# A change to a kernel

A Trainium2 kernel in raw Bass. Each change is traced through the code before it is run; then its result is given, and at the end why.

## The inputs

The reference program's inputs, by name, type and shape:

~~~text
L0_attn_u: float32 [2, 4096, 256]
L0_attn_pre_norm_w: float32 [256]
L0_attn_in_proj_w: float32 [768, 256]
L0_attn_short_w: float32 [768, 1, 3]
L0_attn_short_b: float32 [768]
L0_attn_log_poles: float32 [256, 16, 1]
L0_attn_residues: float32 [256, 16]
L0_attn_D_skip: float32 [256]
L0_attn_out_proj_w: float32 [256, 256]
L0_attn_post_norm_w: float32 [256]
L0_attn_l1_w: float32 [672, 256]
L0_attn_l2_w: float32 [672, 256]
L0_attn_l3_w: float32 [256, 672]
L0_ffn_W1: float32 [1024, 256]
L0_ffn_b1: float32 [1024]
L0_ffn_W2: float32 [256, 1024]
L0_ffn_b2: float32 [256]
L0_ffn_scale: float32 []
~~~

## The kernel

This version passes the check below. Parts that the changes do not touch are left out, as marked.

~~~python
from contextlib import ExitStack
import concourse.bass as bass
from concourse import mybir
ALU = mybir.AluOpType
ACT = mybir.ActivationFunctionType
F32 = mybir.dt.float32
F32R = mybir.dt.float32r
P = 128
B, L, D = 2, 4096, 256
TOKENS = B * L
KB = D // P
STATES = 16
TAPS = 3
ZB = 3 * D // P
# ... lines 15 to 18 left out
FULL, REST = FF // P, FF % P
FB = FULL + 1
H = 1024
HB = H // P
EPS_LN, EPS_RMS = 1e-5, 1e-6
TA = 512
CA = TA // P
UA = TOKENS // TA
# ... lines 27 to 30 left out
QUAD = 4
TOEPS_EARLY = 2
TC = 256
CC = TC // P
UC = TOKENS // TC
UCB = UC // B
LORA = 4
def valid(n, units):
    return 0 <= n < units
def wait(eng, sem, value):
    if value > 0:
        eng.wait_ge(sem, value)
# ... lines 43 to 49 left out
def build(nc, x, pre_w, in_w, short_w, short_b, lp_chan, lp_group, lp_flat, res_chan, res_group,
          d_skip, out_w, post_w, l1_w, l2_w, l3_w, w1, b1, w2, b2, scale, out):
    x2_dram = nc.dram_tensor("x2_scratch", (P, KB, TOKENS), F32, kind="Internal").ap()
    taps_dram = nc.dram_tensor("taps_scratch", (D, 2 * CH), F32, kind="Internal").ap()
    toep_dram = nc.dram_tensor("toep_scratch", (GROUPS - TOEPS_EARLY, P, GC, CH), F32, kind="Internal").ap()
    lora_dram = nc.dram_tensor("lora_scratch", (4 * LORA, D), F32, kind="Internal").ap()
    with ExitStack() as whole:
        def sb(ctx, name, shape, dt=F32):
            return ctx.enter_context(nc.sbuf_tensor(name, shape, dt))
        def ps(ctx, name, shape):
            return ctx.enter_context(nc.psum_tensor(name, shape, F32))
        def sem(ctx, name):
            return ctx.enter_context(nc.semaphore(name))
        ident = sb(whole, "ident", [P, P])
        neg_half = sb(whole, "neg_half", [P, 2, CA])
# ... lines 65 to 73 left out
        wout = [sb(whole, f"wout_{s}", [P, KB, D], F32R) for s in "hl"]
        wl1 = [sb(whole, f"wl1_{s}", [P, KB, FULL * P], F32R) for s in "hl"]
        wl2 = [sb(whole, f"wl2_{s}", [P, KB, FULL * P], F32R) for s in "hl"]
        wrest = [sb(whole, f"wrest_{s}", [P, KB, 2 * REST], F32R) for s in "hl"]
        wl3 = [sb(whole, f"wl3_{s}", [P, FULL, D], F32R) for s in "hl"]
        wstack = sb(whole, "wstack", [3 * REST, D], F32R)
        with ExitStack() as early:
# ... lines 81 to 86 left out
            own = sb(early, "own", [P, 2, KB * B, BC])
            own_high = sb(early, "own_high", [P, 2, KB * B, BC])
            later = sb(early, "later", [P, 2, KB * B, BC])
            x2_out = [sem(early, f"x2_out{i}") for i in range(2)]
# ... lines 91 to 95 left out
            phase_a(nc, whole, sb, ps, sem, locals())
            phase_b(nc, sb, ps, sem, locals())
        phase_c(nc, sb, ps, sem, locals())
def phase_a(nc, whole, sb, ps, sem, v):
    ident, neg_half, seq = v["ident"], v["neg_half"], v["seq"]
    norm_scale, norm_shift = v["norm_scale"], v["norm_shift"]
    x2_dram, taps_dram = v["x2_dram"], v["taps_dram"]
# ... lines 103 to 109 stand in the diff
        win = sb(ctx, "win", [P, KB, 3 * D])
        win_r = [win_high, sb(ctx, "win_l", [P, KB, 3 * D], F32R)]
        pre = sb(ctx, "pre", [P, KB])
        sw = sb(ctx, "sw", [P, ZB, TAPS])
        sbias = sb(ctx, "sbias", [P, ZB])
        lpc = sb(ctx, "lpc", [P, KB, STATES])
        rc = sb(ctx, "rc", [P, KB, STATES])
        dsk = sb(ctx, "dsk", [P, KB])
        back = sb(ctx, "back", [P, CH])
# ... lines 119 to 125 stand in the diff
        apart = sb(ctx, "apart", [P, CA])
        apart2 = sb(ctx, "apart2", [P, CA])
        spread_sum = sb(ctx, "spread_sum", [P, CA])
# ... lines 129 to 159 stand in the diff
            if n is None:
                return range(FIRST_POWERS)
            if not 0 <= n <= LAST_POWERS:
                return range(0)
            at = FIRST_POWERS + 2 * (2 * n + i // 3)
            return range(at, min(at + 2, KB * STATES))
        def matrices_at(u):
            steps_left, count = UA - LAST_POWERS - 3, GROUPS - TOEPS_EARLY
            i = u - LAST_POWERS - 3
            return range(TOEPS_EARLY + i * count // steps_left, TOEPS_EARLY + (i + 1) * count // steps_left)
# ... lines 170 to 176 stand in the diff
            def load_rows(u):
                if u >= XBUFS:
                    sp.wait_ge(S["zn_done"], rows_done(u - XBUFS))
                    sp.wait_ge(S["zn_first"], ROWS_HERE)
                sp.dma_start(xa[:, u % XBUFS], x_rows[u]).then_inc(x_in[u % XBUFS], 16)
            load_rows(0)
            for k in range(KB):
                sp.dma_start(win[:, k], v["in_w"][k * P:(k + 1) * P]).then_inc(win_in[k], 16)
            load_rows(1)
            for dst, src in ((sw, v["short_w"]), (sbias, v["short_b"]), (dsk, v["d_skip"])):
                sp.dma_start(dst[:], src).then_inc(small_in, 16)
            for u in range(2, XBUFS + 1):
                load_rows(u)
            for u in range(UA):
                if u + XBUFS + 1 < UA:
                    load_rows(u + XBUFS + 1)
# ... lines 193 to 201 left out
                if u > LAST_POWERS + 2:
                    for g in matrices_at(u):
                        sp.dma_start(v["toep_dram"][g - TOEPS_EARLY], toeplitz_rows(taps_dram, g)
                                     ).then_inc(v["toep_written"], 16)
                if u == LAST_POWERS + 1:
                    sp.wait_ge(S["taps_ready"], KB + 1)
                    sp.dma_start(taps_dram.rearrange("(p k) t -> p k t", k=KB), taps[:]
# ... lines 209 to 222 stand in the diff
            nc.gpsimd.affine_select(ident[:], ident[:], [[-1, P]], ALU.is_equal, 0.0, base=0,
                                    channel_multiplier=1).then_inc(S["consts"], 1)
            def scan_consts():
                own, own_high, later = v["own"], v["own_high"], v["later"]
                nc.gpsimd.iota(v["to_end"][:], [[0, 1]], base=CH - 1, channel_multiplier=-1,
                               allow_small_or_imprecise_dtypes=True).then_inc(v["bconst"], 1)
                nc.gpsimd.iota(v["ahead"][:], [[-1, CH]], base=CH, channel_multiplier=0,
# ... lines 230 to 237 left out
                for t, base in zip(rows, (0, -P // 2)):
                    nc.gpsimd.affine_select(t, t, [[-pair_rows, 2], [-STATES, KB], [0, B * BC]], ALU.is_ge, 0.0,
                                            base=base, channel_multiplier=1).then_inc(v["bconst"], 1)
                pool.wait_ge(v["bconst"], 8)
                for t, base in zip(rows, (0, P // 2)):
                    nc.gpsimd.affine_select(t, t, [[pair_rows, 2], [STATES, KB], [0, B * BC]], ALU.is_ge, 0.0,
# ... lines 244 to 246 left out
                nc.gpsimd.tensor_tensor(own[:], own[:], own_high[:], ALU.add).then_inc(v["bconst"], 1)
                pool.wait_ge(v["bconst"], 11)
                nc.gpsimd.memset(own[:, :, :, BC - 1:], 0.0).then_inc(v["bconst"], 1)
            def row_scales(u):
                cols = slice(u * CA, (u + 1) * CA)
                even, odd = stats[:, u % 2, :, 1:3], stats[:, u % 2, :, 4:6]
                done = CHAIN * u
                pool.wait_ge(S["bn_done"], CA * (u + 1))
                nc.gpsimd.tensor_tensor(apart[:], stats[:, u % 2, :, 1], stats[:, u % 2, :, 4], ALU.subtract
                                        ).then_inc(S["chain"], 1)
                nc.gpsimd.tensor_tensor(both[:], even, odd, ALU.add).then_inc(S["chain"], 1)
                pool.wait_ge(S["chain"], done + 1)
                nc.gpsimd.tensor_scalar(apart[:], apart[:], (D / 4.0) ** 0.5, None, ALU.mult
                                        ).then_inc(S["chain"], 1)
                pool.wait_ge(S["chain"], done + 2)
                nc.gpsimd.tensor_scalar(minus[:], both[:, :, 0], -0.5, None, ALU.mult).then_inc(S["chain"], 1)
                pool.wait_ge(S["chain"], done + 3)
                nc.gpsimd.tensor_tensor(apart2[:], apart[:], apart[:], ALU.mult).then_inc(S["chain"], 1)
                pool.wait_ge(S["chain"], done + 5)
                nc.gpsimd.tensor_tensor(spread_sum[:], apart2[:], both[:, :, 1], ALU.add
                                        ).then_inc(S["chain"], 1)
                pool.wait_ge(S["chain"], done + 6)
                nc.gpsimd.tensor_scalar(arg[:, 0], spread_sum[:], 1.0 / D, EPS_LN, ALU.mult, ALU.add
                                        ).then_inc(S["chain"], 1)
                nc.gpsimd.tensor_scalar(arg[:, 1], spread_sum[:], (1.0 + EPS_RMS) / D, EPS_RMS * EPS_LN,
                                        ALU.mult, ALU.add).then_inc(S["chain"], 1)
                pool.wait_ge(S["chain"], done + 8)
                nc.gpsimd.tensor_tensor(norm_scale[:, :, cols], arg[:], neg_half[:], ALU.pow
                                        ).then_inc(S["chain"], 1)
                pool.wait_ge(S["chain"], done + 9)
# ... lines 277 to 305 stand in the diff
            act.dma_start(lpc[:], v["lp_chan"]).then_inc(lpc_in, 16)
            act.dma_start(rc[:], v["res_chan"]).then_inc(rc_in, 16)
            act.dma_start(pre[:], v["pre_w"]).then_inc(pre_in, 16)
            act.wait_ge(S["consts"], 2)
            nc.scalar.activation(warm[:], neg_half[:, 0, 0:1], ACT.Exp)
            act.wait_ge(lpc_in, 16)
            def powers(steps):
                for i in steps:
                    wait(act, S["tap_sum"], i - POWERS + 1)
                    s, kb = divmod(i, KB)
                    nc.scalar.activation(pole_pow[:, i % POWERS], back[:], ACT.Exp,
                                         scale=lpc[:, kb, s:s + 1]).then_inc(S["tap_exp"], 1)
            def norm_rows(u, chunks):
                act.wait_ge(x_in[u % XBUFS], 16 * (u // XBUFS + 1))
                act.wait_ge(S["root_done"], 2 * u + 1)
                wait(act, S["zt_done"], KB * (u - 1))
                for c in chunks:
                    col = u * CA + c
                    nc.scalar.activation(zn[:, u % 2, c], xa[:, u % XBUFS, c], ACT.Identity,
                                         scale=norm_scale[:, 1, col:col + 1],
                                         bias=norm_shift[:, 1, col:col + 1]).then_inc(S["zn_done"], 1)
# ... lines 327 to 351 stand in the diff
                act.wait_ge(win_in[k], 16)
                nc.scalar.activation(win_r[0][:, k], win[:, k], ACT.Copy, scale=pre[:, k:k + 1]
                                     ).then_inc(S["win_high_done"], 1)
            powers(powers_at(None)[8:])
            norm_rows(0, range(CA - ROWS_HERE))
            for b in range(KB):
                turned_high(0, b)
            norm_rows(1, range(CA))
            act.wait_ge(small_in, 16 * 3)
            for n in range(UA + 2):
                for i in range(ZB):
                    if valid(n, UA):
                        first_tap(n, i)
                    if i in (0, 3) and valid(n + 1, UA):
                        turned_high(n + 1, i // 3)
                    if i in (1, 3) and valid(n - 1, UA):
                        gate_rows(n - 1, i // 2)
                    if i >= 2 and valid(n + 2, UA):
# ... lines 370 to 372 left out
                if n == LAST_POWERS + 3:
                    act.wait_ge(v["poles_in"], 48)
                    act.wait_ge(v["bconst"], 2)
                    nc.scalar.activation(v["collect_first"][:], v["lpb_first"][:, 0:QUAD * P], ACT.Exp,
                                         scale=v["to_end"][:, 0:1]).then_inc(v["collect_early"], 1)
        @block.vector
        def _(dve):
            nc.vector.memset(taps[:], 0.0).then_inc(S["taps_ready"], 1)
            def measure(u, c):
                if c == 0:
                    dve.wait_ge(x_in[u % XBUFS], 16 * (u // XBUFS + 1))
                    wait(dve, S["chain"], CHAIN * (u - 2) + 2)
                nc.vector.bn_stats(stats[:, u % 2, c], xa[:, u % XBUFS, c]).then_inc(S["bn_done"], 1)
            def long_taps(steps):
                dve.wait_ge(S["taps_ready"], 1)
                for i in steps:
# ... lines 389 to 391 left out
                    nc.vector.scalar_tensor_tensor(taps[:, kb, 0:CH], pole_pow[:, i % POWERS],
                                                   rc[:, kb, s:s + 1], taps[:, kb, 0:CH],
                                                   ALU.mult, ALU.add).then_inc(S["tap_sum"], 1)
            def skip_tap():
                dve.wait_ge(S["tap_sum"], KB * STATES)
                for k in range(KB):
                    nc.vector.tensor_tensor(taps[:, k, CH - 1:CH], taps[:, k, CH - 1:CH],
# ... lines 399 to 411 stand in the diff
            for c in range(CA):
                measure(0, c)
            dve.wait_ge(rc_in, 16)
            long_taps(powers_at(None)[:8])
            for c in range(CA):
                measure(1, c)
            dve.wait_ge(S["root_done"], 1)
            for c in range(CA - ROWS_HERE, CA):
                norm_here(c)
            dve.wait_ge(pre_in, 16)
            for k in range(KB):
                dve.wait_ge(S["win_high_done"], k + 1)
                nc.vector.scalar_tensor_tensor(win_r[1][:, k], win[:, k], pre[:, k:k + 1],
                                               win_r[0][:, k].bitcast(F32), ALU.mult, ALU.subtract
                                               ).then_inc(S["win_low_done"], 1)
            for b in range(KB):
                turned_low(0, b)
            long_taps(powers_at(None)[8:])
            for c in range(CA):
                measure(2, c)
            dve.wait_ge(small_in, 16 * 3)
            for n in range(UA + 2):
# ... lines 434 to 439 stand in the diff
                    if i in (0, 3):
                        if valid(n + 1, UA):
                            turned_low(n + 1, i // 3)
                    elif valid(n + 3, UA):
# ... lines 444 to 450 stand in the diff
                    skip_tap()
        @block.tensor
        def _(pe):
            pe.wait_ge(S["consts"], 6)
            def turn_rows(u, b):
                pe.wait_ge(S["zn_done"], rows_done(u))
                pe.wait_ge(S["zn_first"], ROWS_HERE)
                if u > 0:
                    pe.wait_ge(S["zl_done"], KB * u + b)
                for c in range(CA):
                    mm = nc.tensor.transpose(turned_bank(u, b)[:, c * P:(c + 1) * P], zn[:, u % 2, c, b * P:(b + 1) * P], ident[:])
# ... lines 462 to 472 stand in the diff
                wait(pe, S["conv_done"], b - SLOTS + 1)
                if i == 0:
# ... lines 475 to 494 stand in the diff
            pe.wait_ge(S["chain"], CHAIN - 1)
            keep_running(spare, 15)
            pe.wait_ge(S["root_done"], 1)
            keep_running(spare, 3)
            for c in range(ROWS_HERE):
                pe.wait_ge(S["zn_first"], c + 1)
                keep_running(spare, 3)
            pe.wait_ge(S["zn_done"], 1)
            keep_running(spare, 3)
            for n in steps():
                for i in range(ZB):
                    if n == i == 0:
                        keep_running(spare, 4)
                        for b in range(KB):
                            pe.wait_ge(S["zh_done"], b + 1)
                            keep_running(spare, 4)
                    if valid(n, UA):
                        project(n, i)
                    if i == 0 and valid(n + 1, UA):
                        turn_rows(n + 1, 0)
                    if i == 2 and n == UA:
                        pe.wait_ge(S["zl_done"], KB * UA)
                        keep_running(last_spare, 11)
                    if i == 2 and valid(n - 1, UA):
                        turn_gated(n - 1, 1)
                    if i == 2 and n == UA:
                        keep_running(last_spare, 13)
                    if i == 3 and valid(n + 1, UA):
                        turn_rows(n + 1, 1)
                    if i == 4 and valid(n, UA):
                        turn_gated(n, 0)
def phase_b(nc, sb, ps, sem, v):
# ... lines 527 to 529 left out
    TOEPS, HALF = 8, P // 2
    PAIRS = GC // KB
    SEAM = GROUPS - 4
    with ExitStack() as ctx:
# ... lines 534 to 537 left out
        decay = sb(ctx, "decay", [P, 2, 2 * KB * B * BC])
# ... lines 539 to 543 left out
        ps_s = [ps(ctx, f"ps_s{i}", [P, KB * COLS]) for i in range(2)]
        ps_y = [ps(ctx, f"ps_y{i}", [P, 2, 512]) for i in range(2)]
# ... lines 546 to 561 left out
        def gather_first(eng, k, c, pairs, done):
            row = k * COLS + c
            eng.dma_start(v["yin"][pairs, k, c * CH:(c + 1) * CH],
                          seq[row:row + 1, pairs].rearrange("p i k c -> p i (k c)")).then_inc(done, 16)
        def pairs_of(g):
            return slice(g * PAIRS, (g + 1) * PAIRS)
        block = ctx.enter_context(nc.Block())
        @block.sync
        def _(sp):
# ... lines 571 to 581 left out
            for i in range(2):
                sp.wait_ge(v["x2_out"][i], 16 * UA // 2)
            sp.dma_start(v["x2s"][:], v["x2_dram"][:, :, 0:TC]).then_inc(v["x2_in"], 16)
            sp.wait_ge(y_done, SEAM)
            for c in range(CC):
                gather_first(sp, 0, c, slice(0, SEAM * PAIRS), v["y_first"][0])
            sp.wait_ge(y_done, GROUPS)
            for c in range(CC):
                gather_first(sp, 0, c, slice(SEAM * PAIRS, P), v["y_first"][1])
            sp.wait_ge(v["x2_in"], 16)
        @block.gpsimd
        def _(pool):
# ... lines 594 to 608 left out
            for k, (dst, at) in enumerate(((v["wl2"], 0), (v["wl1"], REST))):
                pool.wait_ge(raw_in[k], 16)
                for kk in range(KB):
                    nc.gpsimd.tensor_scalar(raw[:, k, kk], raw[:, k, kk], post[:, kk:kk + 1], 1.0,
                                            ALU.mult, ALU.mult).then_inc(split, 1)
# ... lines 614 to 617 left out
                for piece, (high, low) in parts:
                    nc.gpsimd.tensor_copy(high, piece).then_inc(split, 1)
# ... lines 620 to 629 left out
            for k, (stage, high, low) in enumerate(((raw_out, wout[0][:], wout[1][:]),
# ... lines 631 to 634 left out
                nc.gpsimd.tensor_copy(high, stage).then_inc(split, 1)
                count += 1
                pool.wait_ge(split, count)
                nc.gpsimd.tensor_tensor(low, stage, high.bitcast(F32), ALU.subtract).then_inc(split, 1)
# ... lines 639 to 657 left out
        def _(act):
            act.wait_ge(poles_in, 48)
            act.wait_ge(bconst, BCONSTS)
            def gather(q):
                wait(act, s_mm, QUAD * (q - 1))
                first = q * QUAD
# ... lines 664 to 670 left out
            def powers(g):
                wait(act, scan_done, g - 1)
                nc.scalar.activation(decay[:, g % 2], later[:].rearrange("p a c j -> p (a c j)"), ACT.Copy,
                                     scale=pole_chunk[:, g:g + 1]).then_inc(decay_done, 1)
# ... lines 675 to 677 left out
            def take(g):
                act.wait_ge(y_mm, g + 1)
                nc.scalar.activation(seq[:, pairs_of(g)].rearrange("p (r a) k c -> p r (a k c)", r=2),
                                     ps_y[g % 2][:, :, 0:2 * P], ACT.Copy).then_inc(y_done, 1)
            nc.scalar.activation(pole_chunk[:], lpg[:], ACT.Exp, scale=float(CH)).then_inc(pole_done, 1)
# ... lines 683 to 698 left out
        def _(dve):
# ... lines 700 to 704 left out
            for g in range(GROUPS):
# ... lines 706 to 708 left out
                nc.vector.scalar_tensor_tensor(inflow[:, g % 2, :, 1:], ends, rg[:, g:g + 1],
                                               own[:].rearrange("p a c j -> p a (c j)")[:, :, 0:KB * COLS - 1],
                                               ALU.mult, ALU.mult).then_inc(inflow_done, 1)
# ... lines 712 to 714 left out
                nc.vector.tensor_tensor_scan(state[:, g % 2].rearrange("p a c -> p (a c)"), decay[:, g % 2],
                                             inflow[:, g % 2].rearrange("p a c -> p (a c)"), 0.0,
                                             ALU.mult, ALU.add).then_inc(scan_done, 1)
        @block.tensor
        def _(pe):
            def states_of(g):
# ... lines 721 to 725 left out
                for j in range(PAIRS):
                    at = (g % QUAD) * P + j * 2 * STATES
                    weights = v["collect_first"] if g < QUAD else collect[:, g // QUAD % 2]
                    mm = nc.tensor.matmul(ps_s[g % 2][j * 2 * STATES:(j + 1) * 2 * STATES],
# ... lines 730 to 732 left out
                mm.then_inc(s_mm, 1)
# ... lines 734 to 736 left out
            for g in range(GROUPS):
# ... lines 738 to 746 left out
                for j in range(PAIRS):
                    for k in range(KB):
                        mm = nc.tensor.matmul(out_of(g, j)[k * HALF:(k + 1) * HALF],
                                              seq[:, g * PAIRS + j, k], matrix[:, KB * j + k],
                                              start=(j % 2 == 0), stop=False, skip_group_check=True)
                mm.then_inc(toep_mm, 1)
                pe.wait_ge(spread_done, g + 1)
                pe.wait_ge(scan_done, g + 1)
                for a in range(2):
                    for r in range(2):
                        rows = slice(r * HALF, (r + 1) * HALF)
                        mm = nc.tensor.matmul(out_of(g, 2 * r + a), state[rows, g % 2, a], spread[rows, g % 2],
                                              start=False, stop=(a == 1), skip_group_check=True)
                mm.then_inc(y_mm, 1)
            for _ in range(18):
                nc.tensor.transpose(ps_s[0][:], v["ident"][:], v["ident"][:])
def phase_c(nc, sb, ps, sem, v):
    ident, neg_half, seq = v["ident"], v["neg_half"], v["seq"]
# ... lines 765 to 767 left out
    x2_dram, lora_dram, yin = v["x2_dram"], v["lora_dram"], v["yin"]
# ... lines 769 to 779 left out
    with ExitStack() as ctx:
# ... lines 781 to 793 left out
        yt = [sb(ctx, f"yt_{s}", [P, KB, TC], F32R) for s in "hl"]
        yrow = sb(ctx, "yrow", [P, 2, CC, D])
        rows = sb(ctx, "rows", [P, CC, D])
        zt = [sb(ctx, f"mt_{s}", [P, KB, TC], F32R) for s in "hl"]
        xt = [sb(ctx, f"xt_{s}", [P, KB, TC], F32R) for s in "hl"]
        gate = sb(ctx, "gate", [P, 2, TC])
        prod = sb(ctx, "prod", [P, 2, TC])
        pt = [sb(ctx, f"pt_{s}", [P, FULL, TC], F32R) for s in "hl"]
# ... lines 802 to 804 left out
        ht = [sb(ctx, f"ht_{s}", [P, HB, TC], F32R) for s in "hl"]
# ... lines 806 to 815 left out
        sums = sb(ctx, "sums", [P, CC])
        mark_act = sb(ctx, "mark_act", [P, 1])
        ps_t = ps(ctx, "ps_rt", [P, KB, TC])
# ... lines 819 to 829 left out
        S = {n: sem(ctx, "c_" + n) for n in names.split()}
# ... lines 831 to 856 left out
        def _(sp):
# ... lines 858 to 876 left out
            for n in steps():
                w = n - OUT_AT
                made, first = batch_of_rows(n), batch_of_weights(n)
                if first is not None:
                    sp.wait_ge(S["weight_add"], ADDS * first + ADDS // 2)
# ... lines 882 to 888 left out
                if valid(n + 2, UC):
# ... lines 890 to 892 left out
                    sp.dma_start(x2s[:], x2_dram[:, :, (n + 2) * TC:(n + 3) * TC]).then_inc(S["x2_in"], 16)
# ... lines 894 to 907 left out
                    sp.dma_start(scale_s[:], bass.AP(v["scale"].tensor, 0, [[0, P], [1, 1]])
                                 ).then_inc(S["consts_in"], 16)
# ... lines 910 to 916 left out
        def _(pool):
            def inverse_root(var, to, done, n):
                pool.wait_ge(S[var], n + 1)
                nc.gpsimd.tensor_tensor(sc[:, to], sc[:, to], neg_half[:, 0, 0:CC], ALU.pow
                                        ).then_inc(S[done], 1)
# ... lines 922 to 946 left out
        def _(act):
            def high_parts(made, pieces):
                for i in pieces:
                    adds = KB * (i + 1) if i < LORA else LORA * (KB + i - LORA + 1)
                    act.wait_ge(S["weight_add"], ADDS * made + adds)
                    src, high, low = piece(i)
                    nc.scalar.activation(high, src, ACT.Copy).then_inc(S["weight_high"], 1)
            def load_table(function):
                nc.scalar.activation(mark_act[:], neg_half[:, 0, 0:1], function)
            def first_norm(n):
                act.wait_ge(S["xa_in"], 16 * (n + 1))
                for c in range(CC):
                    col = n * CC + c
                    nc.scalar.activation(xa[:, c], xa[:, c], ACT.Identity, scale=ln_scale[:, col:col + 1],
                                         bias=ln_shift[:, col:col + 1]).then_inc(S["xhat_done"], 1)
            def product_high(n, m):
# ... lines 963 to 965 left out
                high, src = product_views(m)[:2]
                nc.scalar.activation(high, src, ACT.Copy).then_inc(S["ph_done"], 1)
# ... lines 968 to 973 left out
            def last_norm(w, c):
                act.wait_ge(S["f_shift"], 3 * (w + 1))
                act.wait_ge(S["f_stat"], 2 * CC * (w + 1))
                nc.scalar.activation(frow[:, c], frow[:, c], ACT.Identity, scale=sc[:, 2, c:c + 1],
                                     bias=shift[:, 2, c:c + 1]).then_inc(S["f_norm"], 1)
            def hidden(h):
# ... lines 980 to 982 left out
                for m in range(HB):
# ... lines 984 to 990 left out
                    nc.scalar.activation(hid[:, m % HIDS], block_of, ACT.Gelu,
                                         bias=b1s[:, m:m + 1]).then_inc(S["hid_done"], 1)
                    if m == 1:
                        act.wait_ge(S["hid_done"], b)
                        nc.scalar.activation(ht[0][:, 0], hid[:, 0], ACT.Copy).then_inc(S["hh_even"], 1)
            for n in steps():
                u, h, w = n - 1, n - FFN_AT, n - OUT_AT
                made, first = batch_of_rows(n), batch_of_weights(n)
# ... lines 999 to 1017 left out
                if valid(u, UC):
                    act.wait_ge(S["xt_mm"], u + 1)
                    wait(act, S["h_mm"], HB * u)
                    nc.scalar.activation(xt[0][:], ps_t[:], ACT.Copy).then_inc(S["xh_done"], 1)
                if valid(n + 1, UC):
# ... lines 1023 to 1027 left out
                    for c in range(CC):
                        nc.scalar.activation(rows[:, c], yrow[:, (n + 1) % 2, c], ACT.Square,
                                             accum_out=sums[:, c:c + 1]).then_inc(S["squared"], 1)
                    act.wait_ge(S["rms_done"], n + 2)
                    for c in range(CC):
                        nc.scalar.activation(rows[:, c], yrow[:, (n + 1) % 2, c], ACT.Copy,
                                             scale=sc[:, 3, c:c + 1]).then_inc(S["zm_done"], 1)
# ... lines 1035 to 1037 left out
                    nc.scalar.activation(zt[0][:], ps_t[:], ACT.Copy).then_inc(S["zh_done"], 1)
# ... lines 1039 to 1044 left out
        def _(dve):
# ... lines 1046 to 1055 left out
            def split_low(low, src, high, done):
                nc.vector.tensor_tensor(low, src, high.bitcast(F32), ALU.subtract).then_inc(S[done], 1)
            def gate_y(n, part):
                if part == 0:
# ... lines 1060 to 1068 left out
                    nc.vector.tensor_tensor(ordered, back, ordered, ALU.mult).then_inc(S["yf_done"], 1)
# ... lines 1070 to 1090 left out
            def product_low(n, m):
                high, src, low = product_views(m)
                if m < ACT_HIGHS:
                    dve.wait_ge(S["ph_done"], ACT_HIGHS * n + m + 1)
                else:
                    dve.wait_ge(S["prod_done"], FB * n + m + 1)
                    nc.vector.tensor_copy(high, src).then_inc(S["high_here"], 1)
# ... lines 1098 to 1121 left out
            def scaled_odd(made):
                dve.wait_ge(S["xl_done"], UCB * made + 1)
                dve.wait_ge(S["consts_in"], 16 * 3)
                cols = [t[:, :, 2:2 + 4 * LORA:2].bitcast(F32) for t in xt]
                nc.vector.tensor_tensor(odd[:], cols[0], cols[1], ALU.add).then_inc(S["odd_done"], 1)
# ... lines 1127 to 1146 left out
            def low_part(made, i, done):
                dve.wait_ge(S["weight_high"], PIECES * made + i + 1)
                src, high, low = piece(i)
                split_low(low, src, high, done)
            def last_sum(w):
# ... lines 1152 to 1155 left out
                nc.vector.tensor_tensor(frow[:], ps_w[:], b2s[:].unsqueeze(1).broadcast_to([P, CC, D]),
                                        ALU.add).then_inc(S["f_done"], 1)
# ... lines 1158 to 1166 left out
            for n in steps():
                u, h, w = n - 1, n - FFN_AT, n - OUT_AT
                made, first = batch_of_rows(n), batch_of_weights(n)
# ... lines 1170 to 1229 left out
                if valid(n, UC):
# ... lines 1231 to 1233 left out
                    nc.vector.tensor_tensor(acc, ps_m[:], acc, ALU.add).then_inc(S["a_done"], 1)
# ... lines 1235 to 1240 left out
                    for c in range(CC):
                        nc.vector.scalar_tensor_tensor(x1[:, n % KEPT, c], acc[:, c], sc[:, 0, c:c + 1],
                                                       xb[:, c], ALU.mult, ALU.add).then_inc(S["x1_done"], 1)
                if valid(n + 1, UC):
                    dve.wait_ge(S["zh_done"], n + 2)
# ... lines 1246 to 1259 left out
        def _(pe):
            def product(out, lhs, rhs, blocks, closed=True, passes=PASSES, low_ready=None,
                        filler=0):
                todo = [(a, b, kk) for a, b in passes for kk in range(blocks)]
                for j, (a, b, kk) in enumerate(todo):
# ... lines 1265 to 1267 left out
                    mm = nc.tensor.matmul(out, lhs(a, kk), rhs(b, kk), start=(j == 0),
# ... lines 1269 to 1275 left out
            def transpose_unit(dst, src):
                for b in range(KB):
                    for c in range(CC):
                        mm = nc.tensor.transpose(dst[:, b, chunk(c)], src[:, c, b * P:(b + 1) * P], ident[:])
                return mm
            def mlp_block(n, m):
# ... lines 1282 to 1285 left out
                if m == 0:
                    keep_running(BEFORE_HIGH.get(n, 0))
                    pe.wait_ge(S["zh_done"], n + 1)
                bank = ring[m % RING]
                if m < FULL:
                    for side, w in enumerate((wl1, wl2)):
                        mm = product(bank[:, side], lambda a, kk: w[a][:, kk, m * P:(m + 1) * P],
# ... lines 1293 to 1295 left out
                else:
                    mm = product(bank[0:2 * REST, 0], lambda a, kk: wrest[a][:, kk],
                                 lambda b, kk: zt[b][:, kk], KB)
                mm.then_inc(S["ml_mm"], 1)
            def out_projection(n):
# ... lines 1301 to 1310 left out
                for c in range(CC):
                    mm = product(ps_o[:, c], lambda a, kk: yt[a][:, kk, chunk(c)],
                                 lambda b, kk: wout[b][:, kk], KB)
                mm.then_inc(S["o_mm"], 1)
            def mlp_down(n):
# ... lines 1316 to 1322 left out
                for c in range(CC):
                    product(ps_m[:, c], lambda a, m: pt[a][:, m, chunk(c)],
                            lambda b, m: wl3[b][:, m], FULL, closed=False)
                    mm = nc.tensor.matmul(ps_m[:, c], pstack[:, chunk(c)], wstack[:],
                                          start=False, stop=True)
                mm.then_inc(S["m_mm"], 1)
            def ffn_up(h, n, first):
                pe.wait_ge(S["xl_done"], h + 1)
                for m in range(HB):
# ... lines 1332 to 1337 left out
                    if first is not None:
                        pe.wait_ge(S["weight_low1"], LORA * first + m * P // D + 1)
                    product(ring[(m + 2) % RING][:, 0], lambda a, kk: we1[a][:, kk, m * P:(m + 1) * P],
                            lambda b, kk: xt[b][:, kk], KB).then_inc(S["h_mm"], 1)
            def ffn_down(h, c):
# ... lines 1343 to 1348 left out
                mm = product(ps_w[:, c], lambda a, m: ht[a][:, m, chunk(c)], lambda b, m: we2[b][:, m], HB,
                             low_ready=(S["hl_done"], HB * (h + 1)) if c == 0 else None)
                if c == CC - 1:
                    mm.then_inc(S["w2_mm"], 1)
            def turn_scaled(n):
# ... lines 1354 to 1365 left out
                wait(pe, S["zl_done"], n)
                transpose_unit(ps_t, rows).then_inc(S["zt_mm"], 1)
            def turn_second(u):
                pe.wait_ge(S["xn_done"], CC * (u + 1))
                pe.wait_ge(S["zl_done"], min(u + 2, UC))
                wait(pe, S["xl_done"], u)
                transpose_unit(ps_t, rows).then_inc(S["xt_mm"], 1)
            for n in steps():
                u, h = n - 1, n - FFN_AT
                first = batch_of_weights(n)
# ... lines 1376 to 1443 left out
~~~

## The check

Each version is built for the chip and then run in the instruction-level simulator with its race detector on. The run must end, and the outputs must be finite and agree with the reference within bounds. A version can fail by a data race, a semaphore race, a deadlock, NaN or inf, wrong values, a read of memory that it has not written, or a refusal by the build. The simulator fills memory that was never written with NaN and refuses most reads of bytes that still belong to an earlier tile.

## Change 1, to the kernel above

~~~diff
--- before.py
+++ after.py
@@ -103,7 +103,7 @@
     POWERS = 16
     FIRST_POWERS, LAST_POWERS = 18, 3
     ROWS_HERE = 2
-    HALF, HALO, SLOTS, XBUFS = TA // 2, TAPS - 1, 3, 3
+    HALF, OVER, SLOTS, XBUFS = TA // 2, TAPS - 1, 5, 3
     ORDER = (2, 4, 3, 5, 0, 1)
     with ExitStack() as ctx:
         win_high = sb(ctx, "win_h", [P, KB, 3 * D], F32R)
@@ -119,7 +119,7 @@
         warm = sb(ctx, "warm", [P, 1])
         pole_pow = sb(ctx, "pole_pow", [P, POWERS, CH])
         taps = sb(ctx, "taps", [P, KB, 2 * CH])
-        zero_halo = sb(ctx, "zero_halo", [P, KB, HALO])
+        zero = sb(ctx, "zero", [P, OVER])
         xa = sb(ctx, "xa", [P, XBUFS, CA, D])
         stats = sb(ctx, "stats", [P, 2, CA, 6])
         both = sb(ctx, "both", [P, CA, 2])
@@ -129,31 +129,33 @@
         minus = sb(ctx, "minus", [P, CA])
         arg = sb(ctx, "arg", [P, 2, CA])
         zn = sb(ctx, "zn", [P, 2, CA, D])
-        zt = [sb(ctx, f"zt_{s}", [P, 2, KB, HALO + TA], F32R) for s in "hl"]
-        conv = sb(ctx, "conv", [P, ZB - KB, TA])
-        x2c = sb(ctx, "x2c", [P, 2, KB, TA])
+        zt = [sb(ctx, f"zt_{s}", [P, 2, KB, TA], F32R) for s in "hl"]
+        conv = sb(ctx, "conv", [P, ZB - KB, OVER + TA])
+        x2c = sb(ctx, "x2c", [P, 2, KB, OVER + TA])
         x2_tap = sb(ctx, "x2_tap", [P, TA])
         xv = sb(ctx, "xv", [P, KB, TA])
         ps_t = ps(ctx, "ps_t", [P, TA])
-        ps_x = ps(ctx, "ps_x", [P, CA, P])
-        ps_z = [ps(ctx, f"ps_z{i}", [P, 2, TA]) for i in range(SLOTS)]
+        ps_x = [ps(ctx, f"ps_x{j}", [P, CA, P]) for j in range(KB)]
+        ps_z = [ps(ctx, f"ps_z{i}", [P, TA]) for i in range(SLOTS)]
         win_in = [sem(ctx, f"win_in{k}") for k in range(KB)]
         lpc_in, rc_in, pre_in, small_in = (sem(ctx, n) for n in ("lpc_in", "rc_in", "pre_in", "small_in"))
         x_in = [sem(ctx, f"x_in{i}") for i in range(XBUFS)]
         x2_out = v["x2_out"]
         names = """taps_out consts tap_exp tap_sum taps_ready win_high_done win_low_done bn_done chain root_done
-                   halo_done zn_done zn_first zt_done zh_done zl_done z_mm tap_done tap_extra mid_done conv_done x2_done
+                   carried x2_carried opened zn_done zn_first zt_done zh_done zl_done z_mm tap_done tap_extra mid_done conv_done x2_done
                    xv_done xt_done xs_done"""
         S = {n: sem(ctx, "a_" + n) for n in names.split()}
         CHAIN = 9
         x_rows = v["x"].rearrange("(n c p) d -> n p c d", c=CA, p=P)
-        def conv_of(m, u):
-            out = x2c[:, u % 2, m] if m < KB else conv[:, m - KB]
-            return out.rearrange("p (a t) -> p a t", a=2)
+        def sums(m, u):
+            return x2c[:, u % 2, m] if m < KB else conv[:, m - KB]
+        def sums_of(m, u, tap):
+            at = TAPS - 1 - tap
+            return sums(m, u)[:, at:at + TA]
         def slot(b):
             return ps_z[b % SLOTS]
-        def tap_of(b, tap):
-            return slot(b)[:, :, tap:tap + HALF]
+        def opens(u):
+            return u % (UA // B) == 0
         def steps():
             return range(-2, UA + 2)
         def powers_at(n, i=0):
@@ -170,7 +172,7 @@
         def rows_done(u):
             return CA * (u + 1) - ROWS_HERE
         def turned_bank(u, b):
-            return ps_x[:].rearrange("p c t -> p (c t)") if (u, b) == (0, 1) else ps_t[:]
+            return ps_x[0][:].rearrange("p c t -> p (c t)") if (u, b) == (0, 1) else ps_t[:]
         block = ctx.enter_context(nc.Block())
         @block.sync
         def _(sp):
@@ -209,14 +211,14 @@
                                  ).then_inc(S["taps_out"], 16)
                 sp.wait_ge(S["x2_done"], u + 1)
                 sp.wait_ge(S["conv_done"], ZB * (u + 1))
-                sp.dma_start(x2_dram[:, :, u * TA:(u + 1) * TA], x2c[:, u % 2]).then_inc(x2_out[u % 2], 16)
+                sp.dma_start(x2_dram[:, :, u * TA:(u + 1) * TA], x2c[:, u % 2, :, 0:TA]).then_inc(x2_out[u % 2], 16)
             sp.wait_ge(S["taps_out"], 16)
         @block.gpsimd
         def _(pool):
             nc.gpsimd.iota(back[:], [[-1, CH]], base=CH - 1, channel_multiplier=0,
                            allow_small_or_imprecise_dtypes=True).then_inc(S["consts"], 1)
             nc.gpsimd.memset(neg_half[:], -0.5).then_inc(S["consts"], 1)
-            nc.gpsimd.memset(zero_halo[:], 0.0).then_inc(S["consts"], 1)
+            nc.gpsimd.memset(zero[:], 0.0).then_inc(S["consts"], 1)
             nc.gpsimd.memset(v["neg_one"][:], -1.0).then_inc(S["consts"], 1)
             nc.gpsimd.memset(ident[:], 1.0).then_inc(S["consts"], 1)
             pool.wait_ge(S["consts"], 5)
@@ -277,29 +279,32 @@
                 for kind in (1, 0):
                     nc.gpsimd.tensor_tensor(norm_shift[:, kind, cols], norm_scale[:, kind, cols], minus[:],
                                             ALU.mult).then_inc(S["root_done"], 1)
-            def halo(u):
-                wait(pool, S["zh_done"], KB * u)
-                wait(pool, S["zl_done"], KB * u)
-                wait(pool, S["z_mm"], ZB * (u - 1))
-                first = u % (UA // B) == 0
-                for part in zt:
-                    before = zero_halo[:] if first else part[:, 1 - u % 2, :, TA:].bitcast(F32)
-                    nc.gpsimd.tensor_copy(part[:, u % 2, :, 0:HALO], before).then_inc(S["halo_done"], 1)
+            def carry(u, j):
+                pool.wait_ge(S["xv_done"], KB * u + j + 1)
+                pair = conv[:].rearrange("p (a k) t -> p k a t", k=KB)[:, j]
+                nc.gpsimd.tensor_copy(pair[:, :, 0:OVER], pair[:, :, TA:]).then_inc(S["carried"], 1)
+            def carry_x2(u):
+                pool.wait_ge(S["x2_done"], u + 1)
+                pool.wait_ge(S["conv_done"], ZB * (u + 1))
+                wait(pool, x2_out[1 - u % 2], 16 * ((u + 1) // 2))
+                nc.gpsimd.tensor_copy(x2c[:, 1 - u % 2, :, 0:OVER], x2c[:, u % 2, :, TA:]
+                                      ).then_inc(S["x2_carried"], 1)
             scan_consts()
             for n in steps():
-                if valid(n + 1, UA):
-                    halo(n + 1)
                 if valid(n + 2, UA):
                     row_scales(n + 2)
                 if valid(n, UA):
                     for j in range(KB):
                         pool.wait_ge(S["conv_done"], ZB * n + 2 * (j + 1))
                         wait(pool, S["xt_done"], KB * (n - 1) + j + 1)
-                        nc.gpsimd.tensor_tensor(xv[:, j], conv[:, j], conv[:, KB + j], ALU.mult
+                        nc.gpsimd.tensor_tensor(xv[:, j], conv[:, j, 0:TA], conv[:, KB + j, 0:TA], ALU.mult
                                                 ).then_inc(S["xv_done"], 1)
+                        carry(n, j)
+                        if j == 0 and n > 0:
+                            carry_x2(n - 1)
                     pool.wait_ge(S["conv_done"], ZB * n + 5)
                     pool.wait_ge(S["tap_extra"], n + 1)
-                    nc.gpsimd.tensor_tensor(x2c[:, n % 2, 0], x2c[:, n % 2, 0], x2_tap[:], ALU.add
+                    nc.gpsimd.tensor_tensor(sums_of(0, n, 2), sums_of(0, n, 2), x2_tap[:], ALU.add
                                             ).then_inc(S["x2_done"], 1)
         @block.scalar
         def _(act):
@@ -327,25 +332,27 @@
             def turned_high(u, b):
                 act.wait_ge(S["zt_done"], KB * u + b + 1)
                 wait(act, S["z_mm"], ZB * (u - 1))
-                wait(act, S["halo_done"], KB * u)
-                nc.scalar.activation(zt[0][:, u % 2, b, HALO:], turned_bank(u, b), ACT.Copy).then_inc(S["zh_done"], 1)
+                nc.scalar.activation(zt[0][:, u % 2, b], turned_bank(u, b), ACT.Copy).then_inc(S["zh_done"], 1)
             def first_tap(u, i):
                 m, b = ORDER[i], ZB * u + i
                 act.wait_ge(S["z_mm"], b + 1)
                 if i < 2 * KB:
-                    wait(act, S["xv_done"], KB * (u - 1) + i // 2 + 1)
+                    wait(act, S["carried"], KB * (u - 1) + i // 2 + 1)
                 else:
-                    wait(act, x2_out[u % 2], 16 * (u // 2))
-                nc.scalar.activation(conv_of(m, u), tap_of(b, 2), ACT.Identity, scale=sw[:, m, 2:3],
+                    wait(act, S["x2_carried"], u)
+                if opens(u):
+                    nc.scalar.activation(sums(m, u)[:, 0:OVER], zero[:], ACT.Identity, scale=1.0,
+                                         bias=sbias[:, m:m + 1]).then_inc(S["opened"], 1)
+                nc.scalar.activation(sums_of(m, u, 0), slot(b)[:], ACT.Identity, scale=sw[:, m, 0:1],
                                      bias=sbias[:, m:m + 1]).then_inc(S["tap_done"], 1)
                 if i == 4:
                     wait(act, S["x2_done"], u)
-                    nc.scalar.activation(x2_tap[:].rearrange("p (a t) -> p a t", a=2), tap_of(b, 0), ACT.Copy,
-                                         scale=sw[:, m, 0:1]).then_inc(S["tap_extra"], 1)
+                    nc.scalar.activation(x2_tap[:], slot(b)[:], ACT.Copy, scale=sw[:, m, 2:3]
+                                         ).then_inc(S["tap_extra"], 1)
             def gate_rows(u, j):
                 act.wait_ge(S["xt_done"], KB * u + j + 1)
                 nc.scalar.activation(seq[:, :, j, u * CA:(u + 1) * CA],
-                                     ps_x[:].rearrange("p c h -> p h c"), ACT.Copy).then_inc(S["xs_done"], 1)
+                                     ps_x[j][:].rearrange("p c h -> p h c"), ACT.Copy).then_inc(S["xs_done"], 1)
             powers(powers_at(None)[:8])
             act.wait_ge(pre_in, 16)
             for k in range(KB):
@@ -399,13 +406,13 @@
                                             dsk[:, k:k + 1], ALU.add).then_inc(S["taps_ready"], 1)
             def turned_low(u, b):
                 dve.wait_ge(S["zh_done"], KB * u + b + 1)
-                high = zt[0][:, u % 2, b, HALO:]
-                nc.vector.tensor_tensor(zt[1][:, u % 2, b, HALO:], turned_bank(u, b), high.bitcast(F32), ALU.subtract
+                high = zt[0][:, u % 2, b]
+                nc.vector.tensor_tensor(zt[1][:, u % 2, b], turned_bank(u, b), high.bitcast(F32), ALU.subtract
                                         ).then_inc(S["zl_done"], 1)
             def add_tap(u, i, tap, done):
                 m, b = ORDER[i], ZB * u + i
-                nc.vector.scalar_tensor_tensor(conv_of(m, u), tap_of(b, tap), sw[:, m, tap:tap + 1],
-                                               conv_of(m, u), ALU.mult, ALU.add).then_inc(S[done], 1)
+                nc.vector.scalar_tensor_tensor(sums_of(m, u, tap), slot(b)[:], sw[:, m, tap:tap + 1],
+                                               sums_of(m, u, tap), ALU.mult, ALU.add).then_inc(S[done], 1)
             def norm_here(c):
                 nc.vector.tensor_scalar(zn[:, 0, c], xa[:, 0, c], norm_scale[:, 1, c:c + 1],
                                         norm_shift[:, 1, c:c + 1], ALU.mult, ALU.add).then_inc(S["zn_first"], 1)
@@ -434,6 +441,8 @@
                 for i in range(ZB):
                     if valid(n, UA):
                         dve.wait_ge(S["tap_done"], ZB * n + i + 1)
+                        if opens(n):
+                            dve.wait_ge(S["opened"], ZB * (n * B // UA) + i + 1)
                         if i == 4:
                             dve.wait_ge(S["tap_extra"], n + 1)
                         add_tap(n, i, 1, "conv_done" if i == 4 else "mid_done")
@@ -444,7 +453,7 @@
                         measure(n + 3, i - 1 if i < 3 else i - 2)
                     if valid(n, UA) and i != 4:
                         dve.wait_ge(S["mid_done"], (ZB - 1) * n + (i if i < 4 else 4) + 1)
-                        add_tap(n, i, 0, "conv_done")
+                        add_tap(n, i, 2, "conv_done")
                     if i in (0, 3):
                         long_taps(powers_at(n, i))
                 if n == LAST_POWERS:
@@ -462,11 +471,11 @@
                 mm.then_inc(S["zt_done"], 1)
             def turn_gated(u, j):
                 pe.wait_ge(S["xv_done"], KB * u + j + 1)
-                wait(pe, S["xs_done"], KB * u + j)
+                wait(pe, S["xs_done"], KB * (u - 1) + j + 1)
                 if u == 0:
                     pe.wait_ge(S["zl_done"], KB)
                 for c in range(CA):
-                    mm = nc.tensor.transpose(ps_x[:, c], xv[:, j, c * P:(c + 1) * P], ident[:])
+                    mm = nc.tensor.transpose(ps_x[j][:, c], xv[:, j, c * P:(c + 1) * P], ident[:])
                 mm.then_inc(S["xt_done"], 1)
             def project(u, i):
                 m, b = ORDER[i], ZB * u + i
@@ -475,20 +484,19 @@
                     if u == 0:
                         pe.wait_ge(S["win_low_done"], KB)
                     pe.wait_ge(S["zh_done"], KB * (u + 1))
-                    pe.wait_ge(S["halo_done"], KB * (u + 1))
                     pe.wait_ge(S["zl_done"], KB * (u + 1))
                 for a in range(2):
-                    cols = slice(a * HALF, (a + 1) * HALF + HALO)
+                    cols = slice(a * HALF, (a + 1) * HALF)
                     passes = [(w, r, k) for w, r in ((0, 0), (1, 0), (0, 1)) for k in range(KB)]
                     for j, (w, r, k) in enumerate(passes):
-                        mm = nc.tensor.matmul(slot(b)[:, a, 0:HALF + HALO], win_r[w][:, k, m * P:(m + 1) * P],
+                        mm = nc.tensor.matmul(slot(b)[:, cols], win_r[w][:, k, m * P:(m + 1) * P],
                                               zt[r][:, u % 2, k, cols], start=(j == 0),
                                               stop=(j == len(passes) - 1))
                 mm.then_inc(S["z_mm"], 1)
             def keep_running(dst, count):
                 for _ in range(count):
                     nc.tensor.transpose(dst, ident[:], ident[:])
-            spare, last_spare = ps_z[SLOTS - 1][:, 0, 0:P], ps_t[:, 0:P]
+            spare, last_spare = ps_z[SLOTS - 1][:, 0:P], ps_t[:, 0:P]
             keep_running(spare, 16)
             pe.wait_ge(S["bn_done"], CA)
             keep_running(spare, 20)
~~~

### Trace

1. Hunks in order.
 - Constants: `HALO` becomes `OVER` (2), `SLOTS` goes 3→5.
 - Buffers: `zero` [P,2] replaces `zero_halo`. `zt` loses 2 columns; `conv` and `x2c` gain 2. `ps_x` becomes two tensors, `ps_z` five of [P,512].
 - Semaphores: `halo_done` goes; `carried`, `x2_carried`, `opened` come.
 - Helpers: `conv_of`/`tap_of` become `sums`/`sums_of`/`opens`. `turned_bank` uses `ps_x[0]`.
 - SP stores `x2c[:, u % 2, :, 0:TA]`.
 - Pool: `halo` becomes `carry` and `carry_x2`; the x2 add uses `sums_of(0, n, 2)`.
 - ACT: `first_tap` applies tap 0, opens a batch, and scales `x2_tap` by tap 2. `gate_rows` reads `ps_x[j]`.
 - DVE: `add_tap` goes through `sums_of`; tap 2 is last; there is an `opened` wait.
 - PE: `turn_gated` uses `ps_x[j]` with a new count; `project` writes one bank in two halves; `spare` moves.

2. Space. PSUM: `ps_t` 2 KiB, `ps_x` 2 × 2 KiB, `ps_z` 5 × 2 KiB make 16 KiB, all eight banks; the earlier layout used 1+1+6. SBUF per partition: zt −64 B, conv +32, x2c +32, zero −8, no growth. This fits.

3. Arithmetic of the taps. `at = TAPS - 1 - tap` sends z[s] with w0 to column s+2, w1 to s+1, w2 to s. Column c therefore holds bias + w0 z[c-2] + w1 z[c-1] + w2 z[c], the causal sum. Tap 0 covers columns 2..513 and adds the bias, tap 1 covers 1..512, tap 2 covers 0..511. Columns 512 and 513 are left as the next unit's columns 0 and 1, bias included. At u=0 and u=8 `opens` is true and columns 0 and 1 become the bias alone. For m=0, `x2_tap` now carries `sw[:, m, 2:3]` and Pool adds it at columns 0..511, while DVE does only tap 1. The three terms are complete.

4. Is `zero` ordered before ACT reads it? ACT explicitly waits only for `consts` 2, and the memset is the third increment. But `act.wait_ge(S["z_mm"], b + 1)` precedes the opening, and PE starts with `pe.wait_ge(S["consts"], 6)`. Pool's sixth increment follows `pool.wait_ge(S["consts"], 5)`. That chain covers the memset. `sbias` is covered by `small_in` 48.

5. Conv carry. ORDER gives blocks i=0,1 conv rows 0,2 and i=2,3 rows 1,3; the rearrange `"p (a k) t -> p k a t"` at j gives rows j and j+2. They match. Before the copy Pool waits `conv_done` ZB*n+2(j+1): for n=0, j=0 that is 2, after both blocks' tap 2. `xv_done` KB*u+j+1 orders the product's read of columns 0 and 1 before their overwrite. `first_tap(1, 0)` waits `carried` 1, `first_tap(1, 2)` waits 2; at u=15 the values are 29 and 30. Carry (u,j) raises the count to 2u+j+1, so the previous unit's pair is meant each time. ACT's rewrite of columns 2..513 thus follows the copy out of 512..513.

6. Do DVE's reads of columns 0 and 1 see the opening write? It is a separate ACT instruction. `dve.wait_ge(S["opened"], ZB * (n * B // UA) + i + 1)` asks 1..6 at n=0 and 7..12 at n=8 (8*2//16 = 1). One increment comes per block in openings only, so the values are exact. Pool's x2 add waits `conv_done`, behind the same DVE wait. At n=8 the opening comes after `carried` or `x2_carried`, so it lawfully replaces batch 0's leftovers.

7. x2 carry. At Pool step n it runs for u=n-1 into `x2c[n%2]`. Wait `x2_out[1 - u % 2]` to 16*((u+1)//2): u=0 asks nothing; u=1 asks x2_out[0] 16, which is unit 0's store; u=2 asks x2_out[1] 16, unit 1's store; u=14 asks x2_out[1] 112, seven stores of units 1..13. Right buffer, right count. The next store on that semaphore needs Pool's later `x2_done`, so no other DMA can meet the wait; this matters because the Trainium skill's DMA page warns that two DMAs in flight on one semaphore can fill each other's counts.

8. ACT no longer waits on `x2_out`. `wait(act, S["x2_carried"], u)` stands in: carry_x2(u-1) raises the count to u after Pool itself waited for that store. The source tail is final, since `conv_done` ZB*(u+1) and `x2_done` u+1 precede the copy. Its later overwriter, first_tap(u+2), waits for u+2. Closed.

9. Projection in one bank. The a=0 group of six matmuls finishes before the a=1 group begins with start. By the PSUM page of the Trainium skill, that start clears bits over the whole bank but not data, and a=0 needs no further addition. Slot reuse: block b waits `conv_done` b-4, the end of block b-5. For i=4 DVE first waited `tap_extra`, so ACT's second read is finished as well. ACT and DVE never read one bank together: DVE waits `tap_done`, and for i=4 `tap_extra`. Different slots are different banks.

10. Spare transposes write `ps_z[4]`. The last are at n=i=0, before project(0,4) on the same in-order PE, and nothing reads them. `last_spare` waits `zl_done` KB*UA as before.

11. `ps_x`. turn_gated(u,j) waits `xs_done` KB*(u-1)+j+1, exactly after gate_rows(u-1,j): u=1, j=0 asks 1, u=15, j=1 asks 30. With a bank per j that is enough. At u=0 `zl_done` KB covers the borrowing of `ps_x[0]` by turn (0,1), whose low part is read after the high part.

12. Removed `halo` waits. `zt[..., u%2]` is rewritten in turned_high after `z_mm` ZB*(u-1), all of unit u-2's matmuls; DVE's low part follows through `zh_done`. Project waits both `zh_done` and `zl_done` KB*(u+1). No printed reader of halo columns remains.

13. Could the new waits close a cycle? At n=1, ACT first_tap(1,4) needs `x2_carried` 1: Pool step 1 after xv j=0, needing `conv_done` 8 (ACT blocks 0,1, earlier) and `xt_done` 1 (PE step 0, i=4). At n=2 Pool also needs unit 0's store, which asks `x2_done` 1 and `conv_done` 6, both past. SP's earlier load_rows(4) needs norm rows of unit 1, done before the loop. For middle n, load_rows(n+2) needs rows of n-1, issued at ACT step n-3. PE's turn_gated(n-1,1) at i=2 needs gate_rows(n-2,1), ACT step n-1. Last step, n=UA: gate_rows(15,1) needs turn_gated(15,1), whose xv came at Pool step 15. Every edge points backwards. SP lines 193–201 are left out; no verdict is drawn from them.

14. Operand rules. Pool touches only SBUF (`conv`, `x2c`), never PSUM. DVE's STT has one PSUM input. Shapes agree: [P,512] sums with a [P,512] slot, [P,2,2] carry, [P,2,512] store against x2_dram. All transposes land in [P,128] of one bank.

15. Weighing: no fault was met. The riskiest new access is the write of `x2c[:, 1 - u % 2, :, 0:OVER]` against the outgoing store; `wait(pool, x2_out[1 - u % 2], 16 * ((u + 1) // 2))` closes it. The forecast is a pass, with residual doubt about unseen lines.

Verdict before the run: it passes the check (chance of passing: 90 in 100).

### Result

The version passed the check. It also gave the right result on a Trainium2 chip.

## Why change 1 passed

A near version failed with a data race:

~~~text
PsumBankConflict: PSUM bank conflict (core 0): DVE READ(ps_z4) and the earlier Activation READ(ps_z4) both use PSUM bank 7, partitions 0-31, and nothing orders them: the earlier instruction is Activation instruction #51 and engine DVE is only synchronized with Activation instructions through #50.
Prior Instruction I-863 : ACT Activation out=[dt.float32@x2_tap_set:[[512, 128], [1, 512]]] in=[dt.float32@ps_z4_set:[[512, 128], [1, 512]], 0, dt.float32@sw_set+2:[[18, 128], [1, 1]], 0] func=ActivationFunctionType.Copy  update:S[a_tap_extra]++1
[cut]
~~~

From that version to this one:

~~~diff
--- before.py
+++ after.py
@@ -444,4 +444,6 @@
                         if opens(n):
                             dve.wait_ge(S["opened"], ZB * (n * B // UA) + i + 1)
+                        if i == 4:
+                            dve.wait_ge(S["tap_extra"], n + 1)
                         add_tap(n, i, 1, "conv_done" if i == 4 else "mid_done")
                     if i in (0, 3):
@@ -479,6 +481,4 @@
                 m, b = ORDER[i], ZB * u + i
                 wait(pe, S["conv_done"], b - SLOTS + 1)
-                if (b - SLOTS) % ZB == 4:
-                    wait(pe, S["tap_extra"], (b - SLOTS) // ZB + 1)
                 if i == 0:
                     if u == 0:
~~~

The change shrinks each `ps_z` slot to one bank. At i == 4, two ACT instructions read the same slot: the tap 0 activation, then the `x2_tap` copy, which now carries tap 2. DVE reads that slot for tap 1.

`tap_done` marks only the first ACT read. What keeps DVE off the copy is `dve.wait_ge(S["tap_extra"], n + 1)` ahead of `add_tap`.

The near version lacked that line and had PE wait on `tap_extra` before reusing the slot. Its message names both reads: ACT `I-863`, updating `a_tap_extra`, and a DVE read of `ps_z4`, with DVE synchronized only through instruction #50 while the copy is #51. That matches a wait that ends at `tap_done`. The PE wait ordered the next write, not this read.

Here the PE wait is redundant. The i == 4 `conv_done` comes after DVE's `tap_extra` wait, and `project` waits for `conv_done` at `b - SLOTS + 1`.

The deciding rule comes from the message, and the Trainium skill's PSUM page agrees: two engines may not access one bank and quadrant at once, reads included. The `tap_extra` wait already stood in the kernel before the change.

Carries, opening columns and bank reuse are each closed by their waits.

The trace in hindsight. The forecast was right. Step 9 decided it: it closed the `ps_z` slots with `tap_done` and, for i == 4, `tap_extra`, which is the ordering the near version lacked. The final step ranked the `x2c` carry against the outgoing store as riskiest; its count closes, at u = 14 being 112, seven stores. Step 13 dated the norm rows to "ACT step n-3", which partly rests on left-out lines 370 to 372, and it left SP lines 193–201 open. The simulator and chip runs completed, so no hang arose there on either account.

To carry over. When a change alters PSUM slots that two engines read, check that the second engine waits for the last read by the first, not only its first one; a wait by the next writer does not order two readers.
